# Attention phase: filler writes to a scratch tile interleaved with the Pool engine's row gathers

A Trainium2 kernel in raw Bass, reviewed for correctness before it was run.

## The reference

~~~python
import numpy as np
import jax
import jax.numpy as jnp
def _softmax(x, axis=-1):
    return jax.nn.softmax(x, axis=axis)
def _gelu(x):
    return jax.nn.gelu(x, approximate=True)
def _silu(x):
    return jax.nn.silu(x)
def _sigmoid(x):
    return jax.nn.sigmoid(x)
def _layernorm(x, axis=-1, eps=1e-05):
    m = jnp.mean(x, axis=axis, keepdims=True)
    v = jnp.var(x, axis=axis, keepdims=True)
    return (x - m) / jnp.sqrt(v + eps)
def _scatter_add(tgt, idx, src, axis=0):
    return tgt.at[idx].add(src)
def _segment_sum(src, seg, n):
    return jax.ops.segment_sum(src, seg, n)
kernel_name = 'mk_gnn_preln_d2_gnn_r8_99bfd8'
def setup_inputs(seed: int=0):
    np.random.seed(seed)
    _w = jnp.asarray
    def _rec_inputs():
        import jax
        import jax.numpy as jnp
        _gk = jax.random.key(seed)
        x = 7.22e-05 + 1 * jax.random.normal(jax.random.fold_in(_gk, 1), (6250, 256), jnp.float32)
        src = jax.random.randint(jax.random.fold_in(_gk, 2), (100000,), 0, 6250, jnp.int32)
        dst = jax.random.randint(jax.random.fold_in(_gk, 3), (100000,), 0, 6250, jnp.int32)
        _o = jnp.argsort(dst, stable=True)
        src = src[_o]
        dst = dst[_o]
        edge_attr_128 = 9.41057e-06 + 1 * jax.random.normal(jax.random.fold_in(_gk, 11), (100000, 128), jnp.float32)
        node_vec1 = jax.random.uniform(jax.random.fold_in(_gk, 13), (6250, 1), jnp.float32, 0.0, 0.999973)
        node_vec1_n2 = jax.random.uniform(jax.random.fold_in(_gk, 14), (6250, 1), jnp.float32, 0.0, 0.999973)
        return (x, src, dst, edge_attr_128, node_vec1, node_vec1_n2)
    x, src, dst, edge_attr_128, node_vec1, node_vec1_n2 = _rec_inputs()
    def _L0_gnn_setup():
        import jax, jax.numpy as jnp
        import numpy as np
        import math
        N = 4096
        E = N * 16
        D = 256
        H = 8
        DH = 32
        TD = H * DH
        FFN = 1024
        L = 2
        EPS = 1e-05
        def _layernorm(x, g, b):
            mu = jnp.mean(x, axis=-1, keepdims=True)
            var = jnp.mean(jnp.square(x - mu), axis=-1, keepdims=True)
            return (x - mu) * jax.lax.rsqrt(var + EPS) * g + b
        key = jax.random.key(seed)
        ks = jax.random.split(key, 16)
        w = lambda k, *s: jax.random.normal(k, s, dtype=jnp.float32) * 0.02
        return {'x': jax.random.normal(ks[0], (N, D), dtype=jnp.float32), 'edge_index': jax.random.randint(ks[1], (2, E), 0, N, dtype=jnp.int64).astype(jnp.int32), 'w_in': w(ks[2], D, D), 'b_in': jnp.zeros((D,), jnp.float32), 'ln1_g': jnp.ones((L, D), jnp.float32), 'ln1_b': jnp.zeros((L, D), jnp.float32), 'ln2_g': jnp.ones((L, D), jnp.float32), 'ln2_b': jnp.zeros((L, D), jnp.float32), 'wq': w(ks[3], L, D, TD), 'bq': jnp.zeros((L, TD), jnp.float32), 'wk': w(ks[4], L, D, TD), 'bk': jnp.zeros((L, TD), jnp.float32), 'wv': w(ks[5], L, D, TD), 'bv': jnp.zeros((L, TD), jnp.float32), 'wo': w(ks[6], L, TD, D), 'bo': jnp.zeros((L, D), jnp.float32), 'w1': w(ks[7], L, D, FFN), 'b1': jnp.zeros((L, FFN), jnp.float32), 'w2': w(ks[8], L, FFN, D), 'b2': jnp.zeros((L, D), jnp.float32)}
    _L0_gnn_all = _L0_gnn_setup()
    _L0_gnn_in = {k: v for k, v in _L0_gnn_all.items() if k in ('w_in', 'b_in', 'ln1_g', 'ln1_b', 'ln2_g', 'ln2_b', 'wq', 'bq', 'wk', 'bk', 'wv', 'bv', 'wo', 'bo', 'w1', 'b1', 'w2', 'b2')}
    del _L0_gnn_all
    def _L1_gnn_setup():
        import jax, jax.numpy as jnp
        import numpy as np
        NUM_NODES = 6250
        NUM_EDGES = 200000
        NODE_DIM = 256
        EDGE_DIM = 128
        MAX_IN_DEGREE = 512
        MAX_OUT_DEGREE = 512
        key = jax.random.key(seed)
        ks = jax.random.split(key, 12)
        x = jax.random.normal(ks[0], (NUM_NODES, NODE_DIM), dtype=jnp.float32)
        edge_index = jax.random.randint(ks[1], (2, NUM_EDGES), 0, NUM_NODES, dtype=jnp.int64 if jax.config.read('jax_enable_x64') else jnp.int32)
        edge_attr = jax.random.normal(ks[2], (NUM_EDGES, EDGE_DIM), dtype=jnp.float32)
        voronoi_values = jax.random.uniform(ks[3], (NUM_NODES, 1), dtype=jnp.float32)
        centralities = jax.random.uniform(ks[4], (NUM_NODES, 1), dtype=jnp.float32)
        z_in = jax.random.normal(ks[5], (MAX_IN_DEGREE, NODE_DIM), dtype=jnp.float32)
        z_out = jax.random.normal(ks[6], (MAX_OUT_DEGREE, NODE_DIM), dtype=jnp.float32)
        W_cent = jax.random.normal(ks[7], (1, NODE_DIM), dtype=jnp.float32) * 0.5
        b_cent = jnp.zeros((NODE_DIM,), dtype=jnp.float32)
        W_vor = jax.random.normal(ks[8], (1, NODE_DIM), dtype=jnp.float32) * 0.5
        b_vor = jnp.zeros((NODE_DIM,), dtype=jnp.float32)
        W_sum = jax.random.normal(ks[9], (EDGE_DIM, NODE_DIM), dtype=jnp.float32) * (1.0 / np.sqrt(EDGE_DIM))
        b_sum = jnp.zeros((NODE_DIM,), dtype=jnp.float32)
        return {'x': x, 'edge_index': edge_index, 'edge_attr': edge_attr, 'voronoi_values': voronoi_values, 'centralities': centralities, 'z_in': z_in, 'z_out': z_out, 'W_cent': W_cent, 'b_cent': b_cent, 'W_vor': W_vor, 'b_vor': b_vor, 'W_sum': W_sum, 'b_sum': b_sum}
    _L1_gnn_all = _L1_gnn_setup()
    _L1_gnn_in = {k: v for k, v in _L1_gnn_all.items() if k in ('z_in', 'z_out', 'W_cent', 'b_cent', 'W_vor', 'b_vor', 'W_sum', 'b_sum')}
    del _L1_gnn_all
    return {'x': x, 'src': src, 'dst': dst, 'edge_attr_128': edge_attr_128, 'node_vec1': node_vec1, 'node_vec1_n2': node_vec1_n2, 'L0_gnn_w_in': _L0_gnn_in['w_in'], 'L0_gnn_b_in': _L0_gnn_in['b_in'], 'L0_gnn_ln1_g': _L0_gnn_in['ln1_g'], 'L0_gnn_ln1_b': _L0_gnn_in['ln1_b'], 'L0_gnn_ln2_g': _L0_gnn_in['ln2_g'], 'L0_gnn_ln2_b': _L0_gnn_in['ln2_b'], 'L0_gnn_wq': _L0_gnn_in['wq'], 'L0_gnn_bq': _L0_gnn_in['bq'], 'L0_gnn_wk': _L0_gnn_in['wk'], 'L0_gnn_bk': _L0_gnn_in['bk'], 'L0_gnn_wv': _L0_gnn_in['wv'], 'L0_gnn_bv': _L0_gnn_in['bv'], 'L0_gnn_wo': _L0_gnn_in['wo'], 'L0_gnn_bo': _L0_gnn_in['bo'], 'L0_gnn_w1': _L0_gnn_in['w1'], 'L0_gnn_b1': _L0_gnn_in['b1'], 'L0_gnn_w2': _L0_gnn_in['w2'], 'L0_gnn_b2': _L0_gnn_in['b2'], 'L1_gnn_z_in': _L1_gnn_in['z_in'], 'L1_gnn_z_out': _L1_gnn_in['z_out'], 'L1_gnn_W_cent': _L1_gnn_in['W_cent'], 'L1_gnn_b_cent': _L1_gnn_in['b_cent'], 'L1_gnn_W_vor': _L1_gnn_in['W_vor'], 'L1_gnn_b_vor': _L1_gnn_in['b_vor'], 'L1_gnn_W_sum': _L1_gnn_in['W_sum'], 'L1_gnn_b_sum': _L1_gnn_in['b_sum']}
def reference(x, src, dst, edge_attr_128, node_vec1, node_vec1_n2, L0_gnn_w_in, L0_gnn_b_in, L0_gnn_ln1_g, L0_gnn_ln1_b, L0_gnn_ln2_g, L0_gnn_ln2_b, L0_gnn_wq, L0_gnn_bq, L0_gnn_wk, L0_gnn_bk, L0_gnn_wv, L0_gnn_bv, L0_gnn_wo, L0_gnn_bo, L0_gnn_w1, L0_gnn_b1, L0_gnn_w2, L0_gnn_b2, L1_gnn_z_in, L1_gnn_z_out, L1_gnn_W_cent, L1_gnn_b_cent, L1_gnn_W_vor, L1_gnn_b_vor, L1_gnn_W_sum, L1_gnn_b_sum):
    import jax
    import jax.numpy as jnp
    def _L0_gnn_ref(x, edge_index, w_in, b_in, ln1_g, ln1_b, ln2_g, ln2_b, wq, bq, wk, bk, wv, bv, wo, bo, w1, b1, w2, b2):
        import jax, jax.numpy as jnp
        import numpy as np
        import math
        N = 4096
        E = N * 16
        D = 256
        H = 8
        DH = 32
        TD = H * DH
        FFN = 1024
        L = 2
        EPS = 1e-05
        def _layernorm(x, g, b):
            mu = jnp.mean(x, axis=-1, keepdims=True)
            var = jnp.mean(jnp.square(x - mu), axis=-1, keepdims=True)
            return (x - mu) * jax.lax.rsqrt(var + EPS) * g + b
        n = x.shape[0]
        src0, dst0 = (edge_index[0], edge_index[1])
        deg = jax.ops.segment_sum(jnp.ones_like(src0, jnp.float32), dst0, num_segments=n)
        ar = jnp.arange(n, dtype=src0.dtype)
        src = jnp.concatenate([src0, ar])
        dst = jnp.concatenate([dst0, ar])
        h = x @ w_in + b_in
        scale = 1.0 / math.sqrt(DH)
        for l in range(L):
            xn = _layernorm(h, ln1_g[l], ln1_b[l])
            q = (xn @ wq[l] + bq[l]).reshape(n, H, DH)
            k = (xn @ wk[l] + bk[l]).reshape(n, H, DH)
            v = (xn @ wv[l] + bv[l]).reshape(n, H, DH)
            scores = jnp.einsum('ehd,ehd->eh', q[dst], k[src]) * scale
            m = jax.ops.segment_max(scores, dst, num_segments=n)
            ex = jnp.exp(scores - m[dst])
            z = jax.ops.segment_sum(ex, dst, num_segments=n)
            attn = ex / z[dst]
            agg = jax.ops.segment_sum(attn[:, :, None] * v[src], dst, num_segments=n)
            agg = jnp.where((deg > 0)[:, None, None], agg, 0.0)
            h = h + agg.reshape(n, TD) @ wo[l] + bo[l] * jnp.where(deg > 0, 1.0, 1.0)[:, None] * 0 + agg.reshape(n, TD) @ wo[l] * 0
            h = h - agg.reshape(n, TD) @ wo[l]
            h = h + (agg.reshape(n, TD) @ wo[l] + bo[l]) - bo[l] * 0
            xn2 = _layernorm(h, ln2_g[l], ln2_b[l])
            ffn = jax.nn.gelu(xn2 @ w1[l] + b1[l], approximate=False) @ w2[l] + b2[l]
            h = h + ffn
        return h
    def _L1_gnn_ref(x, edge_index, edge_attr, voronoi_values, centralities, z_in, z_out, W_cent, b_cent, W_vor, b_vor, W_sum, b_sum):
        import jax, jax.numpy as jnp
        import numpy as np
        NUM_NODES = 6250
        NUM_EDGES = 200000
        NODE_DIM = 256
        EDGE_DIM = 128
        MAX_IN_DEGREE = 512
        MAX_OUT_DEGREE = 512
        num_nodes = x.shape[0]
        src = edge_index[0]
        dst = edge_index[1]
        ones = jnp.ones_like(src, dtype=jnp.int32)
        in_deg = jnp.minimum(jax.ops.segment_sum(ones, dst, num_segments=num_nodes), MAX_IN_DEGREE - 1)
        out_deg = jnp.minimum(jax.ops.segment_sum(ones, src, num_segments=num_nodes), MAX_OUT_DEGREE - 1)
        edge_proj = edge_attr @ W_sum + b_sum
        sum3d = jax.ops.segment_sum(edge_proj, src, num_segments=num_nodes)
        cent_term = jax.nn.sigmoid(centralities @ W_cent + b_cent)
        vor_term = jax.nn.sigmoid(voronoi_values @ W_vor + b_vor)
        return x + z_in[in_deg] + z_out[out_deg] + cent_term + vor_term + sum3d
    edge_index = jnp.stack([src, dst])
    h = jnp.maximum(_layernorm(x, axis=-1), 0.0)
    x = x + _L0_gnn_ref(h, edge_index, L0_gnn_w_in, L0_gnn_b_in, L0_gnn_ln1_g, L0_gnn_ln1_b, L0_gnn_ln2_g, L0_gnn_ln2_b, L0_gnn_wq, L0_gnn_bq, L0_gnn_wk, L0_gnn_bk, L0_gnn_wv, L0_gnn_bv, L0_gnn_wo, L0_gnn_bo, L0_gnn_w1, L0_gnn_b1, L0_gnn_w2, L0_gnn_b2)
    h = jnp.maximum(_layernorm(x, axis=-1), 0.0)
    x = x + _L1_gnn_ref(h, edge_index, edge_attr_128, node_vec1, node_vec1_n2, L1_gnn_z_in, L1_gnn_z_out, L1_gnn_W_cent, L1_gnn_b_cent, L1_gnn_W_vor, L1_gnn_b_vor, L1_gnn_W_sum, L1_gnn_b_sum)
    return x
_drawn_inputs = setup_inputs
def setup_inputs(seed=0):
    import zlib
    import numpy as np
    out = dict(_drawn_inputs(seed))
    spreads = {'L0_gnn_b_in': (0.0, 0.1),
     'L0_gnn_ln1_g': (1.0, 0.6),
     'L0_gnn_ln1_b': (0.0, 0.8),
     'L0_gnn_ln2_g': (1.0, 0.6),
     'L0_gnn_ln2_b': (0.0, 0.8),
     'L0_gnn_bq': (0.0, 2.0),
     'L0_gnn_bk': (0.0, 2.0),
     'L0_gnn_bv': (0.0, 0.529),
     'L0_gnn_bo': (0.0, 0.1),
     'L0_gnn_b1': (0.0, 0.468),
     'L0_gnn_b2': (0.0, 0.1),
     'L1_gnn_b_cent': (0.0, 2.0),
     'L1_gnn_b_vor': (0.0, 2.0),
     'L1_gnn_b_sum': (0.0, 0.1)}
    factors = {'node_vec1': 8.0,
     'node_vec1_n2': 8.0,
     'L0_gnn_wq': 8.0,
     'L0_gnn_wk': 8.0,
     'L1_gnn_W_cent': 4.019,
     'L1_gnn_W_vor': 4.273}
    for name, (base, spread) in spreads.items():
        noise = np.random.default_rng([zlib.crc32(name.encode()), seed]).standard_normal(out[name].shape)
        drawn = base * np.exp(spread * noise) if base else spread * noise
        out[name] = jnp.asarray(drawn.astype(out[name].dtype))
    for name, factor in factors.items():
        out[name] = (out[name] * factor).astype(out[name].dtype)
    return out
~~~

## The kernel before

This version passed the check below.

Parts that the change does not touch are left out, as marked.

~~~python
import concourse.bass as bass
from concourse import mybir
from contextlib import ExitStack
f32 = mybir.dt.float32
bf16 = mybir.dt.bfloat16
i32 = mybir.dt.int32
ALU = mybir.AluOpType
ACT = mybir.ActivationFunctionType
AX = mybir.AxisListType
P = 128
N = 6250
E = 100000
D = 256
H = 8
DH = D // H
FF = 1024
L = 2
ED = 128
EPS = 1e-5
SCALE = float(DH) ** -0.5
MAX_DEG = 511
ET = -(-E // P)
LAST = E - 1 - (ET - 1) * P
NT = 50
NTA = NT + 4
NP = NT * P
NPA = NTA * P
PAIRS = NT // 2
PT = ET // 2
GB = 8
UB = 2 * GB
NB = 56
NG = NB * GB
NI = NB * UB
IC = NI // P
RW = P + 1
NBA = 55
BG = NB // H
BK = 32
CW = 2 * BK + P
MW = RW + 3 * P
BIG = 2.0 ** 126
GQ = GB // 2
XW = D + 2 * H + 1
EG = 8
GROUPS = L * NT
YW = ED + 4
TABLES = 4
HELD = 2
PE_AT = GB - 2
FLIGHT = 3
DVE_AT = 2
RING = 3
DUMMY = NP - P
FB = 4
SENTINEL = 1 << 20
# ... lines 57 to 65 left out
def gnn_kernel(nc, x, src_tiles, dst_tiles, src_rows, src_cols, edge_attr, vor_v, cent_v,
               w_in, b_in, ln1_g, ln1_b, ln2_g, ln2_b, wq, bq, wk, bk, wv, bv, wo, bo,
               w1, b1, w2, b2, z_in, z_out, w_cent, b_cent, w_vor, b_vor, w_sum, b_sum, out):
    Hd = nc.dram_tensor("h_scratch", [NPA, D], f32).ap()
    KVd = nc.dram_tensor("kv_scratch", [NPA, 2 * D], f32).ap()
    drel_d = nc.dram_tensor("drel_scratch", [NI * P], bf16).ap()
    key_t = nc.dram_tensor("key_scratch", [NI * P + 2], f32)
    key_d = key_t.ap()
    nt_d = nc.dram_tensor("nt_scratch", [NI], i32).ap()
    src_d = nc.dram_tensor("src_scratch", [P, NI], i32).ap()
    ndrel_d = nc.dram_tensor("ndrel_scratch", [P, NI], f32).ap()
    mask_d = nc.dram_tensor("mask_scratch", [P, NB * MW], bf16).ap()
    chain_d = nc.dram_tensor("chain_scratch", [NB, CW], f32).ap()
    sum_d = [nc.dram_tensor(f"sum_scratch{r}", [NP, YW], f32).ap() for r in range(TABLES)]
    ctx = ExitStack()
    pool = [ctx.enter_context(nc.semaphore(f"sem{n}")) for n in range(96)]
    mask_out = ctx.enter_context(nc.semaphore("mask_out"))
    rows_in = ctx.enter_context(nc.semaphore("rows_in"))
    ring_in = [ctx.enter_context(nc.semaphore(f"ring_in{n}")) for n in range(2 * GB)]
    sc_s = [[ctx.enter_context(nc.semaphore(f"scatter{k}_{r}")) for r in range(TABLES)] for k in range(2)]
    held_s = [ctx.enter_context(nc.semaphore(f"held{r}")) for r in range(TABLES)]
    zi_s = [ctx.enter_context(nc.semaphore(f"z_in{k}")) for k in range(FB)]
    phase = [0]
    def sb(where, name, shape, dt=f32):
        return where.enter_context(nc.sbuf_tensor(f"{name}_{phase[0]}", shape, dt))
    def pb(where, name):
        return where.enter_context(nc.psum_tensor(f"{name}_{phase[0]}", [P, 512], f32))
# ... lines 93 to 96 left out
    with ctx:
# ... lines 98 to 379 left out
        def project(l, held=None, held_dest=None):
            first = l < 0
            known = held is not None
            W = D if first else 3 * D
# ... lines 384 to 492 left out
                                                      scalar2=None, op0=ALU.mult)
                            ins.then_inc(bm, 1)
                            v.wait_ge(bias_mm, 1)
                            v.tensor_tensor(out=bias[:, 0:2 * D], in0=bias[:, 0:2 * D], in1=mma[0][:, 0:2 * D], op=ALU.add)
                            v.tensor_tensor(out=bias[:, 2 * D:W], in0=bias[:, 2 * D:W], in1=mmb[0][:, 0:D],
                                            op=ALU.add).then_inc(wf, 1)
                            for c in range(2):
                                v.tensor_scalar(out=w[:, c, 0:D], in0=w[:, c, 0:D], scalar1=gcol[:, c:c + 1],
                                                scalar2=SCALE, op0=ALU.mult, op1=ALU.mult)
                                ins = v.tensor_scalar(out=w[:, c, D:W], in0=w[:, c, D:W], scalar1=gcol[:, c:c + 1],
                                                      scalar2=None, op0=ALU.mult)
                            ins.then_inc(wf, 1)
                            v.wait_ge(wf, 1)
                            v.tensor_scalar(out=bias[:, 0:D], in0=bias[:, 0:D], scalar1=SCALE, scalar2=None,
                                            op0=ALU.mult).then_inc(bias_ok, 1)
                        else:
                            v.wait_ge(w_in_s, 32)
                        def stats(t, k):
                            v.wait_ge(h_in[k], t * 16 + 16)
                            v.wait_ge(xn_s[k], t)
                            v.bn_stats(out=st[:, k, :], in_=hin[:, k, :]).then_inc(st_s[k], 1)
                            v.wait_ge(st_s[k], t + 1)
                            v.sem_inc(aggr_go, 1)
                            v.bn_aggr(out=mv[:, k, :], in_=st[:, k, :]).then_inc(mv_s[k], 1)
                            v.wait_ge(mv_s[k], t + 1)
                            v.tensor_scalar(out=veps[:, k, :], in0=mv[:, k, 1:2], scalar1=EPS, scalar2=None,
                                            op0=ALU.add).then_inc(ve_s[k], 1)
                        def norm(t, k):
                            if known:
                                n = t * 2 + k
                                v.wait_ge(h_in[k], t * 16 + 16)
                                v.wait_ge(tr_s[k], t)
                                v.tensor_scalar(out=xn[:, k, :], in0=hin[:, k, :],
                                                scalar1=moments[:, bass.ds(n, 1), 0:1].rearrange("p n c -> p (n c)"),
                                                scalar2=scales[:, bass.ds(n, 1)],
                                                op0=ALU.subtract, op1=ALU.mult).then_inc(xn_s[k], 1)
                                return
                            v.wait_ge(rs_s[k], t + 1)
                            v.wait_ge(tr_s[k], t)
                            v.tensor_scalar(out=xn[:, k, :], in0=hin[:, k, :], scalar1=mv[:, k, 0:1],
                                            scalar2=rs[:, k, :], op0=ALU.subtract, op1=ALU.mult).then_inc(xn_s[k], 1)
                        def results(t, k):
                            v.wait_ge(mm_s[k], t + 1)
                            v.wait_ge(kv_out[k], t * 16)
                            if first:
                                v.tensor_tensor(out=res[:, k, :], in0=mma[k][:, 0:D], in1=bias[:, :],
                                                op=ALU.add).then_inc(ev_s[k], 1)
                                return
                            v.tensor_tensor(out=res[:, k, 0:2 * D], in0=mma[k][:, 0:2 * D], in1=bias[:, 0:2 * D], op=ALU.add)
                            v.tensor_tensor(out=res[:, k, 2 * D:W], in0=mmb[k][:, 0:D], in1=bias[:, 2 * D:W],
                                            op=ALU.add).then_inc(ev_s[k], 1)
                            v.wait_ge(ev_s[k], t + 1)
                            v.wait_ge(rd_s[k], t)
                            at = (t * 2 + k) * XW + XW
                            v.tensor_tensor(out=qk[:, k, :], in0=res[:, k, 0:D], in1=res[:, k, D:2 * D],
                                            op=ALU.mult).then_inc(pr_s[k], 1)
                            v.tensor_copy(sums[:, bass.ds(at, D)], res[:, k, 0:D])
                            v.wait_ge(pr_s[k], t + 1)
                            v.tensor_reduce(out=own_t[:, bass.ds((t * 2 + k) * H, H)],
                                            in_=qk[:, k, :].rearrange("p (h d) -> p h d", d=DH),
                                            axis=AX.X, op=ALU.add).then_inc(rd_s[k], 1)
                        if known:
                            v.wait_ge(scales_s, 1)
                            for k in range(2):
                                norm(0, k)
                            with v.Fori(0, PAIRS) as t:
                                norm(t + 1, 0)
                                results(t, 0)
                                norm(t + 1, 1)
                                results(t, 1)
                            return
                        for k in range(2):
                            stats(0, k)
                        for k in range(2):
                            norm(0, k)
                        stats(1, 0)
                        with v.Fori(0, PAIRS) as t:
                            norm(t + 1, 0)
                            stats(t + 1, 1)
                            results(t, 0)
                            norm(t + 1, 1)
                            stats(t + 2, 0)
                            results(t, 1)
                        v.wait_ge(rs_s[0], PAIRS + 2)
                    @block.tensor
                    def _(pe):
                        if not first:
                            pe.wait_ge(bm, 1)
                            for c in range(2):
                                pe.matmul(mma[0][:, 0:2 * D], bmat[:, c, :], w[:, c, 0:2 * D], start=(c == 0), stop=(c == 1))
                            for c in range(2):
                                ins = pe.matmul(mmb[0][:, 0:D], bmat[:, c, :], w[:, c, 2 * D:W], start=(c == 0), stop=(c == 1))
                            ins.then_inc(bias_mm, 1)
                            pe.wait_ge(wf, 2)
                        else:
                            pe.wait_ge(w_in_s, 32)
                        def turn(t, k):
                            pe.wait_ge(xn_s[k], t + 1)
                            pe.wait_ge(xt_s[k], t)
                            for c in range(2):
                                ins = pe.transpose(tp[k][:, c * P:(c + 1) * P], xn[:, k, c * P:(c + 1) * P], ident[:, :])
                            ins.then_inc(tr_s[k], 1)
                        def products(t, k):
                            pe.wait_ge(xt_s[k], t + 1)
                            pe.wait_ge(ev_s[k], t)
                            for c in range(2):
                                ins = pe.matmul(mma[k][:, 0:min(W, 2 * D)], xT[:, k, c * P:(c + 1) * P],
                                                w[:, c, 0:min(W, 2 * D)], start=(c == 0), stop=(c == 1))
                            if not first:
                                for c in range(2):
                                    ins = pe.matmul(mmb[k][:, 0:D], xT[:, k, c * P:(c + 1) * P],
                                                    w[:, c, 2 * D:W], start=(c == 0), stop=(c == 1))
                            ins.then_inc(mm_s[k], 1)
                        for k in range(2):
                            turn(0, k)
                        with pe.Fori(0, PAIRS) as t:
                            products(t, 0)
                            turn(t + 1, 0)
                            products(t, 1)
                            turn(t + 1, 1)
                end_phase()
        def registers(engine, row):
            return nc.values_load_multi_w_load_instructions(
                row, engines=[engine], min_val=0, max_val=NT - 1,
                skip_runtime_bounds_check_because="the table is clamped to NT - 1 and counts from 0")[1]
        def attend(l):
            rounds = [(NBA + 1) // 2, NBA // 2]
            done = [l * 32 * rounds[b] for b in range(2)]
            LAST_N = NBA + 2
            TURN = 2 * RING
            with ExitStack() as ph:
                kv = sb(ph, "kv", [P, RING * UB, 2 * D])
                src_u = sb(ph, "src_u", [P, 2, UB], i32)
                ndrel_u = sb(ph, "ndrel_u", [P, 2, UB])
                drow = sb(ph, "drow", [P, 2, GB * P], bf16)
                masks = sb(ph, "masks", [P, MW], bf16)
                neg_ident = sb(ph, "neg_ident", [P, P])
                chain = sb(ph, "chain", [P, CW])
                hot_q = sb(ph, "hot_q", [P, 2, 4, P])
                hot_s = sb(ph, "hot_s", [P, 2, 4, P])
                prod = sb(ph, "prod", [P, 4, D])
                S = sb(ph, "S", [P, 2, H, UB])
                msg = sb(ph, "msg", [P, 2, 4, XW])
                runs = sb(ph, "runs", [P, 2, P])
                run_l, run_r = runs[:, 0, ::-1], runs[:, 1, :]
                peak = sb(ph, "peak", [P, P])
                ex = sb(ph, "ex", [P, 2, P])
                W = sb(ph, "W", [P, 2, 2 * H, UB])
                ends = sb(ph, "ends", [P, 2, BK])
                left = sb(ph, "left", [P, 2, BK + UB])
                right = sb(ph, "right", [P, BK + 1])
                edges_t = sb(ph, "edges_t", [P, 3, BK])
                own_block = sb(ph, "own_block", [P, H])
                cols = sb(ph, "cols", [P, 8])
                begin, not_first, unit_f, neg_p = cols[:, 0:3], cols[:, 3:6], cols[:, 6:7], cols[:, 7:8]
                top = sb(ph, "top", [P, BK // UB])
                unit_i = sb(ph, "unit_i", [P, 2], i32)
                delta = sb(ph, "delta", [P, BK // UB])
                deltas = sb(ph, "deltas", [P, H])
                scale = sb(ph, "scale", [P, H])
                qe = [ph.enter_context(nc.psum_tensor(f"qe{j}_{l}", [P, 2, 512], f32)) for j in range(2)]
                sum_p = [pb(ph, f"sum_p{j}") for j in range(2)]
                turned = [pb(ph, f"turned{b}") for b in range(2)]
                s = Names(pool)
                consts, dve_ready, pool_go, block_s = s.many(4)
                src_in, ndrel_in, drow_in = s.many(2), s.many(2), s.many(2)
                masks_in, chain_in = s.many(2)
                far_q_s, hot_q_s, far_s_s, hot_s_s = s.many(4)
                q_s, prod_s, red_s, msg_s, wcopy_s, sum_s, add_s = s.many(7)
                scT_s, shift_s, chain_s = s.many(3)
                exp_s, wT_s, w_s, scale_s, rescaled = s.many(5)
                final_s, final_exp = s.many(2)
                CK = 16
                last_mask, in_run, out_run = slice(RW + 2 * P, MW), slice(RW, RW + P), slice(RW + P, RW + 2 * P)
                DVE_E, PE_E = mybir.EngineType.DVE, mybir.EngineType.PE
                def wait(eng, sem, v):
                    if not isinstance(v, int) or v > 0:
                        eng.wait_ge(sem, v)
                def periods(eng, period, first, last):
                    for n in range(first, TURN):
                        period(n, n % 2, n // 2, n % RING)
                    with eng.Fori(1, NBA // TURN) as t:
                        for b in range(TURN):
                            period(t * TURN + b, b % 2, t * RING + b // 2, b % RING)
                    for n in range(NBA // TURN * TURN, last + 1):
                        period(n, n % 2, n // 2, n % RING)
                def has_message(n):
                    return not isinstance(n, int) or 0 <= n - 2 < NBA
                def has_scores(n):
                    return not isinstance(n, int) or n < NBA
                def has_chain(n):
                    return not isinstance(n, int) or 1 <= n <= NBA
                with nc.Block() as block:
                    @block.sync
                    def _(sp):
                        def load_src(n, par):
                            a = src_d[:, bass.ds(n * UB, UB)]
                            wait(sp, prod_s, n * GQ - GQ)
                            sp.dma_start(src_u[:, par, :], a).then_inc(src_in[par], 16)
                        def load_drow(n, f):
                            a = drel_d[bass.ds((n * UB + f * GB) * P, GB * P)].rearrange("(a n) -> a n", a=1).to_broadcast([P, GB * P])
                            wait(sp, far_q_s, n * GQ - GQ + 2 * f + 2)
                            sp.dma_start(drow[:, f, :], a).then_inc(drow_in[f], 16)
                        def period(n, par, t, ring):
                            nxt = not isinstance(n, int) or n + 1 < NBA
                            if nxt:
                                load_src(n + 1, 1 - par)
                                load_drow(n + 1, 0)
                            if not isinstance(n, int) or n > 0:
                                a = ndrel_d[:, bass.ds(n * UB - UB, UB)]
                                wait(sp, far_s_s, n * GQ - 2 * GQ)
                                sp.dma_start(ndrel_u[:, 1 - par, :], a).then_inc(ndrel_in[1 - par], 16)
                            if isinstance(n, int) and n == NBA:
                                return
                            if nxt:
                                load_drow(n + 1, 1)
                            r, c = mask_d[:, bass.ds(n * MW, MW)], chain_d[bass.ds(n, 1), :].to_broadcast([P, CW])
                            wait(sp, chain_s, n * CK)
                            sp.dma_start(masks[:, :], r).then_inc(masks_in, 16)
                            wait(sp, scale_s, n)
                            sp.dma_start(chain[:, :], c).then_inc(chain_in, 16)
                        load_src(0, 0)
                        load_drow(0, 0)
                        load_drow(0, 1)
                        periods(sp, period, 0, NBA)
                        for sem, n in ((masks_in, NBA), (chain_in, NBA), (src_in[0], rounds[0]), (src_in[1], rounds[1]),
                                       (ndrel_in[0], rounds[0]), (ndrel_in[1], rounds[1]), (drow_in[0], NBA), (drow_in[1], NBA)):
                            sp.wait_ge(sem, 16 * n)
                    @block.gpsimd
                    def _(g):
                        g.iota(unit_i[:, 0:1], [[0, 1]], base=0, channel_multiplier=1).then_inc(consts, 1)
                        def period(n, par, t, ring):
                            g.wait_ge(src_in[par], t * 16 + 16)
                            for j in range(GB):
                                if j % 2 == 0:
                                    wait(g, msg_s, n * GQ - RING * GQ + j // 2 + 1)
                                if j >= FLIGHT:
                                    g.wait_ge(ring_in[par * GB + j - FLIGHT], t * 32 + done[par] + 32)
                                elif not isinstance(n, int) or n > 0:
                                    g.wait_ge(ring_in[(1 - par) * GB + GB + j - FLIGHT], (t + par) * 32 + done[1 - par])
                                g.sem_inc(pool_go, 1)
                                for u in (2 * j, 2 * j + 1):
                                    slot = ring * UB + u
                                    g.indirect_dma_start(
                                        out=kv[:, slot, :], out_offset=None, in_=KVd,
                                        in_offset=bass.IndirectOffsetOnAxis(ap=src_u[:, par, u:u + 1], axis=0)
                                    ).then_inc(ring_in[par * GB + j], 16)
                        periods(g, period, 0, NBA - 1)
                        for pair in range(2 * GB):
                            g.wait_ge(ring_in[pair], done[pair // GB] + 32 * rounds[pair // GB])
                    @block.scalar
                    def _(a):
                        a.wait_ge(dve_ready, 4)
                        def hot_for_q(n, q):
                            f, c = q // 2, n * GQ + q
                            hot = hot_q[:, q % 2, :, :].rearrange("p u e -> p (u e)")
                            a.wait_ge(drow_in[f], n * 16 + 16)
                            wait(a, q_s, c - 1)
                            a.activation(hot, drow[:, f, (q % 2) * 4 * P:(q % 2 + 1) * 4 * P], ACT.Abs,
                                         bias=neg_p[:, 0:1]).then_inc(far_q_s, 1)
                            a.wait_ge(far_q_s, c + 1)
                            a.activation(hot, hot, ACT.Relu, bias=ones[:, 0:1], scale=-1.0).then_inc(hot_q_s, 1)
                        def hot_for_sums(m, par, loads, q):
                            c = m * GQ + q
                            hot = hot_s[:, q % 2, :, :].rearrange("p u e -> p (u e)")
                            a.wait_ge(ndrel_in[par], loads * 16)
                            wait(a, sum_s, c - 1)
                            for u in range(4):
                                ins = a.activation(hot_s[:, q % 2, u, :], iota_f[:, :], ACT.Abs,
                                                   bias=ndrel_u[:, par, q * 4 + u:q * 4 + u + 1])
                            ins.then_inc(far_s_s, 1)
                            a.wait_ge(far_s_s, c + 1)
                            a.activation(hot, hot, ACT.Relu, bias=ones[:, 0:1], scale=-1.0).then_inc(hot_s_s, 1)
                        def period(n, par, t, ring):
                            for q in range(GQ):
                                if has_message(n):
                                    c = n * GQ - 2 * GQ + q
                                    a.wait_ge(w_s, n - 1)
                                    wait(a, sum_s, c - 1)
                                    a.activation(msg[:, q % 2, :, D:D + 2 * H],
                                                 W[:, par, :, 4 * q:4 * q + 4].rearrange("p r u -> p u r"),
                                                 ACT.Copy).then_inc(wcopy_s, 1)
                                if q < 2 and has_scores(n):
                                    hot_for_q(n, q + 2)
                                elif q >= 2 and has_scores(n + 1):
                                    hot_for_q(n + 1, q - 2)
                                if q == 1 and has_chain(n):
                                    a.wait_ge(shift_s, n)
                                    wait(a, rescaled, n * 2 - 2)
                                    a.activation(scale[:, :], turned[1 - par][:, 2 * P:2 * P + H], ACT.Exp).then_inc(scale_s, 1)
                                    a.activation(ex[:, 0, :], turned[1 - par][:, 0:P], ACT.Exp).then_inc(exp_s, 1)
                                if q == 2 and has_chain(n):
                                    a.wait_ge(wT_s, n)
                                    wait(a, msg_s, n * GQ - 2 * GQ)
                                    wait(a, wcopy_s, n * GQ - 2 * GQ)
                                    a.activation(W[:, 1 - par, :, :].rearrange("p r u -> p (r u)"), turned[1 - par][:, 0:2 * P],
                                                 ACT.Copy).then_inc(w_s, 1)
                                if q < 3 and has_message(n):
                                    hot_for_sums(n - 2, par, t, q + 1)
                                if q == 3 and has_message(n + 1):
                                    hot_for_sums(n - 1, 1 - par, t + par, 0)
                        hot_for_q(0, 0)
                        hot_for_q(0, 1)
                        periods(a, period, 0, LAST_N)
                        a.wait_ge(final_s, 3)
                        a.activation(kv[:, 3:5, 0:NT * H], kv[:, 1:3, 0:NT * H], ACT.Exp).then_inc(final_exp, 1)
                    @block.vector
                    def _(v):
                        for b in range(2):
                            v.memset(msg[:, b, :, D + 2 * H:XW], 1.0)
                        v.memset(left[:, :, :], -BIG)
                        v.memset(right[:, :], -BIG)
                        v.memset(own_block[:, :], 0.0).then_inc(block_s, 1)
                        v.wait_ge(block_s, 1)
                        for b in range(P // BK):
                            ins = v.memset(own_block[b * BK:b * BK + 1, b * BK // UB:(b + 1) * BK // UB], 1.0)
                        ins.then_inc(block_s, 1)
                        v.memset(begin[:, :], -BIG).then_inc(dve_ready, 1)
                        v.wait_ge(consts, 1)
                        v.tensor_scalar(out=unit_i[:, 1:2], in0=unit_i[:, 0:1], scalar1=UB - 1, scalar2=None,
                                        op0=ALU.bitwise_and)
                        v.tensor_scalar(out=neg_p[:, :], in0=iota_p[:, :], scalar1=-1.0, scalar2=None,
                                        op0=ALU.mult).then_inc(dve_ready, 1)
                        v.wait_ge(dve_ready, 2)
                        v.tensor_copy(unit_f[:, :], unit_i[:, 1:2]).then_inc(dve_ready, 1)
                        v.wait_ge(dve_ready, 3)
                        v.tensor_scalar(out=neg_ident[:, :], in0=ident[:, :], scalar1=-1.0, scalar2=None, op0=ALU.mult)
                        v.tensor_scalar(out=not_first[:, 0:1], in0=unit_f[:, :], scalar1=0.0, scalar2=-BIG,
                                        op0=ALU.is_equal, op1=ALU.mult)
                        v.tensor_scalar(out=not_first[:, 1:2], in0=unit_f[:, :], scalar1=float(UB - 1), scalar2=-BIG,
                                        op0=ALU.is_equal, op1=ALU.mult)
                        v.tensor_scalar(out=not_first[:, 2:3], in0=unit_f[:, :], scalar1=0.0, scalar2=-BIG,
                                        op0=ALU.is_gt, op1=ALU.mult).then_inc(dve_ready, 1)
                        v.wait_ge(dve_ready, 4)
                        def heads(ap):
                            return ap.rearrange("p u (h d) -> p u h d", d=DH)
                        def products(n, par, t, ring, q):
                            for j in (2 * q, 2 * q + 1):
                                v.wait_ge(ring_in[par * GB + j], t * 32 + done[par] + 32)
                            v.wait_ge(q_s, n * GQ + q + 1)
                            wait(v, red_s, n * GQ + q)
                            v.tensor_tensor(out=prod[:, :, :], in0=qe[q % 2][:, :, :].rearrange("p b (u d) -> p (b u) d", d=D),
                                            in1=kv[:, ring * UB + 4 * q:ring * UB + 4 * q + 4, 0:D],
                                            op=ALU.mult).then_inc(prod_s, 1)
                        def scores(n, par, q):
                            v.wait_ge(prod_s, n * GQ + q + 1)
                            wait(v, shift_s, n - 1)
                            v.tensor_reduce(out=S[:, par, :, 4 * q:4 * q + 4].rearrange("p h u -> p u h"),
                                            in_=heads(prod[:, :, :]), axis=AX.X, op=ALU.add).then_inc(red_s, 1)
                        def messages(n, par, ring, q):
                            c = n * GQ - 2 * GQ + q
                            slot = (ring + 1) % RING * UB + 4 * q
                            v.wait_ge(w_s, n - 1)
                            wait(v, sum_s, c - 1)
                            v.tensor_tensor(out=heads(msg[:, q % 2, :, 0:D]), in0=heads(kv[:, slot:slot + 4, D:2 * D]),
                                            in1=turned[par][:, 0:P].rearrange("p (r u) -> p u r", u=UB)[:, 4 * q:4 * q + 4, :]
                                            .unsqueeze(3).to_broadcast([P, 4, H, DH]), op=ALU.mult).then_inc(msg_s, 1)
                        def add(n, q, i, tile):
                            c = n * GB - 2 * GB - DVE_AT + 2 * q + i
                            if i == 0:
                                v.wait_ge(sum_s, n * GQ - 2 * GQ + q)
                            wait(v, add_s, c)
                            at = sums[:, bass.ds(tile * XW, XW)]
                            v.scalar_tensor_tensor(out=at, in0=at, scalar=keep[:, bass.ds(c, 1)], in1=sum_p[i][:, 0:XW],
                                                   op0=ALU.mult, op1=ALU.add).then_inc(add_s, 1)
                        def step(i, k):
                            return i * CK - CK + k
                        def chain_runs(n, par):
                            v.wait_ge(scT_s, n)
                            v.wait_ge(masks_in, n * 16)
                            v.tensor_tensor_scan(run_l, masks[:, 0:P], turned[par][:, 0:P], begin[:, 2:3], ALU.add, ALU.max
                                                 ).then_inc(chain_s, 1)
                            v.tensor_tensor_scan(run_r[:, ::-1], masks[:, 1:RW][:, ::-1], turned[par][:, 0:P][:, ::-1], -BIG,
                                                 ALU.add, ALU.max).then_inc(chain_s, 1)
                            v.wait_ge(chain_s, step(n, 2))
                            v.transpose(ends[:, :, :], runs[:, :, 0:BK]).then_inc(chain_s, 1)
                            wait(v, wT_s, n - 1)
                            v.tensor_tensor(out=ex[:, 1, :], in0=run_l, in1=run_r, op=ALU.max).then_inc(chain_s, 1)
                            v.wait_ge(chain_in, n * 16)
                            v.wait_ge(chain_s, step(n, 3))
                            v.tensor_tensor_scan(left[:, par, 1:BK + 1], chain[:, 0:BK], ends[:, 0, :], -BIG,
                                                 ALU.add, ALU.max).then_inc(chain_s, 1)
                            v.tensor_tensor_scan(right[:, 0:BK][:, ::-1], chain[:, BK:2 * BK][:, ::-1],
                                                 ends[:, 1, ::-1], -BIG, ALU.add, ALU.max).then_inc(chain_s, 1)
                            v.wait_ge(chain_s, step(n, 6))
                            v.transpose(edges_t[:, 0, :], left[:, par, 0:BK]).then_inc(chain_s, 1)
                            v.transpose(edges_t[:, 1, :], right[:, 1:BK + 1]).then_inc(chain_s, 1)
                            v.transpose(edges_t[:, 2, :], left[:, par, UB:UB + BK]).then_inc(chain_s, 1)
                            old = left[:, 1 - par, UB:BK + 1:UB]
                            v.tensor_tensor(out=top[:, :], in0=old, in1=right[:, 0:BK:UB], op=ALU.max).then_inc(chain_s, 1)
                            v.wait_ge(chain_s, step(n, 9))
                            v.tensor_tensor(out=begin[:, :], in0=edges_t[:, :, 0], in1=not_first[:, :],
                                            op=ALU.add).then_inc(chain_s, 1)
                            v.wait_ge(chain_s, step(n, 10))
                            v.tensor_tensor(out=delta[:, :], in0=old, in1=top[:, :], op=ALU.subtract).then_inc(chain_s, 1)
                            v.wait_ge(chain_s, step(n, 11))
                            v.scalar_tensor_tensor(out=ex[:, 0, :], in0=masks[:, in_run], scalar=begin[:, 0:1],
                                                   in1=ex[:, 1, :], op0=ALU.add, op1=ALU.max).then_inc(chain_s, 1)
                            v.wait_ge(chain_s, step(n, 12))
                            v.tensor_tensor(out=deltas[:, :].rearrange("p (b h) -> p b h", h=BK // UB),
                                            in0=delta[:, :].unsqueeze(1).to_broadcast([P, P // BK, BK // UB]),
                                            in1=own_block[:, :].rearrange("p (b h) -> p b h", h=BK // UB),
                                            op=ALU.mult).then_inc(chain_s, 1)
# ... lines 896 to 1018 left out
        def update(l, held=None, held_dest=None):
            FB = FF // P
            with ExitStack() as ph:
# ... lines 1022 to 1065 left out
                PARTS = ((0, 0, 3), (1, 3, 6), (0, 6, EG))
# ... lines 1067 to 1617 left out
def kernel(**inputs):
# ... lines 1619 to 1645 left out
    args = [nc.dram_tensor(f"in_{n}", v.shape, mybir.dt.from_np(v.dtype), kind="ExternalInput").ap()
            for n, v in arrays.items()]
    args.append(nc.dram_tensor("out_0", (NP, D), f32, kind="ExternalOutput").ap())
# ... lines 1649 to 1652 left out
~~~

## The change

The Pool queue in `attend` issues two indirect gathers of K/V rows per ring pair, back to back. The change allocates a small SBUF tile, `spacer`, and clears it on the Pool engine after each gather, so that a short compute instruction separates consecutive descriptor generations. The tile carries no data and nothing reads it, so the phase's results and semaphore counts are meant to stay as they were.

~~~diff
--- before.py
+++ after.py
@@ -644,8 +644,9 @@
                 edges_t = sb(ph, "edges_t", [P, 3, BK])
                 own_block = sb(ph, "own_block", [P, H])
                 cols = sb(ph, "cols", [P, 8])
                 begin, not_first, unit_f, neg_p = cols[:, 0:3], cols[:, 3:6], cols[:, 6:7], cols[:, 7:8]
+                spacer = sb(ph, "spacer", [P, P])
                 top = sb(ph, "top", [P, BK // UB])
                 unit_i = sb(ph, "unit_i", [P, 2], i32)
                 delta = sb(ph, "delta", [P, BK // UB])
                 deltas = sb(ph, "deltas", [P, H])
@@ -736,8 +737,9 @@
                                     g.indirect_dma_start(
                                         out=kv[:, slot, :], out_offset=None, in_=KVd,
                                         in_offset=bass.IndirectOffsetOnAxis(ap=src_u[:, par, u:u + 1], axis=0)
                                     ).then_inc(ring_in[par * GB + j], 16)
+                                    g.memset(spacer[:, :], 0.0)
                         periods(g, period, 0, NBA - 1)
                         for pair in range(2 * GB):
                             g.wait_ge(ring_in[pair], done[pair // GB] + 32 * rounds[pair // GB])
                     @block.scalar
~~~

## The check

The check is the build for the chip, then a run in the instruction-level simulator with its race detector on. The run must end, and the outputs must be finite and agree with the reference within bounds. The ways it can end:

A. it passes
B. a data race: two accesses to the same memory (SBUF, PSUM or DRAM) that nothing orders, a PSUM bank conflict among them
C. a semaphore race: a wait that different increments can meet, or an increment or clear that is not ordered with a wait and can change what the wait sees
D. deadlock or hang: instructions wait on each other for ever, whether the build finds the cycle, the simulator stops, or the run times out
E. NaN or inf turns up in an output or on the way
F. wrong values: finite, but they differ from the reference by more than the check allows
G. a read of memory that was never written or still holds another tile's data, or an access out of bounds
H. the build refuses the kernel: no space, an operand or instruction that the hardware rules do not allow, or a check of the builder such as low-precision accumulation
I. the chip stops the program with an error

## The review, before the run

**What the change touches.** It adds one SBUF tile, `spacer = sb(ph, "spacer", [P, P])`, and one Pool instruction per gather, `g.memset(spacer[:, :], 0.0)`. There is no new semaphore, no new wait and no new reader.

**Space.**
- `spacer` takes 128 × 4 = 512 bytes per partition.
- The visible tiles of `attend` come to about 130 KiB. `kv` is 48 × 512 × 4 = 98304 bytes, `msg` 8736, and `drow`, `hot_q`, `hot_s` and `prod` 4096 each.
- The persistent `sums` adds about 55 KiB, and `keep`, `own_t`, the identity and the iota tiles a few more.
- The Trainium skill's SBUF page gives about 208 KiB usable, so 512 bytes should fit. The hidden persistent tiles leave a small doubt.

**Shape, dtype, engine.** A float32 memset over 128 partitions in SBUF is an ordinary Pool instruction. It touches no PSUM. The size is a multiple of 32 bytes, so later tiles keep their alignment.

**Semaphores.**
- Each gather still ends in `.then_inc(ring_in[par * GB + j], 16)`, two per pair, so each use of a pair adds 32. This matches `t * 32 + done[par] + 32` in the Pool's own wait and in `products`.
- The memset increments nothing, so no count moves and no wait can be met by a different increment.
- `pool_go` is incremented before the two gathers, as before.

**Deadlock.** The memset waits on nothing and cannot block. Pool issues later, but every consumer waits on `ring_in` and every slot reuse waits on `msg_s`. There are 55 × 16 = 880 memsets per layer, far too few to time out.

**Values, NaN, uninitialised reads.** `spacer` is only written, with 0.0. It aliases no live tile, because `sb` holds it for the whole phase. The next phase reuses the bytes after the block and `end_phase()`, like every other tile of `ph`.

**Ordering of the memset against itself.** This is the place that deserves the least trust.
- Every memset writes the same 128 × 128 words.
- For one `j`, the order is gather u = 2j, memset, gather u = 2j+1, memset. No wait lies between those two memsets.
- Across `j` there are waits on `msg_s` and `ring_in`. The memset carries no `.then_inc`, and the gather between two memsets posts only its DMA completion, so no semaphore reports that a memset finished. All 880 writes form a write-after-write chain held only by Pool's program order.

**Is program order enough for the race detector?** The passing code suggests not.
- `v.memset(own_block[:, :], 0.0).then_inc(block_s, 1)` is followed by `v.wait_ge(block_s, 1)` before the same engine writes parts of `own_block`. That wait orders a write after a write on one engine.
- `products` waits on `red_s` before overwriting `prod`, although Vector itself does the reduce that reads it.
- `results` waits on `rd_s[k]` before rewriting `qk`, also Vector against Vector.
- In the visible code, hazards inside one engine other than TensorE are closed by that engine's own semaphore or by a chain through another engine. No elementwise counterexample was found.

The skill's GPSIMD page adds that completion gates whoever waits on an instruction's semaphore and does not hold back the next Pool instruction. On silicon each core rewrites its own 16 partitions with the same zeros, so the bytes come out right. A detector that works from semaphores sees two unordered writes to one tile, already at `n = 0`, `j = 0`. Giving each memset an increment and making the next one wait for it would close the hazard, as would separate destinations.

The remaining way to pass is that the detector accepts program order for two Pool writes to the same partitions.

**Chances.** A 0.31, B 0.60, C 0.01, D 0.02, E 0.005, F 0.005, G 0.01, H 0.03, I 0.01.

Forecast: B

## The result

The version failed with a data race.

~~~text
RaceCondition: Single-core race (core 0)
WRITE(spacer_4) without proper synchronization with prior op WRITE(spacer_4) which is Pool instruction #141, but this WRITE is only synchronized with Pool instructions through #138.
Prior Instruction I-1362 :  PL Memset out=[dt.float32@spacer_4_set:[[128, 128], [1, 128]]] mode=Const constant=0 
Current Instruction I-1366 :  PL Memset out=[dt.float32@spacer_4_set:[[128, 128], [1, 128]]] mode=Const constant=0 
~~~

## The repair

A later version passed the same check. Against the failing version:

~~~diff
--- before.py
+++ after.py
@@ -649,19 +649,19 @@
                 top = sb(ph, "top", [P, BK // UB])
                 unit_i = sb(ph, "unit_i", [P, 2], i32)
                 delta = sb(ph, "delta", [P, BK // UB])
                 deltas = sb(ph, "deltas", [P, H])
                 scale = sb(ph, "scale", [P, H])
                 qe = [ph.enter_context(nc.psum_tensor(f"qe{j}_{l}", [P, 2, 512], f32)) for j in range(2)]
                 sum_p = [pb(ph, f"sum_p{j}") for j in range(2)]
                 turned = [pb(ph, f"turned{b}") for b in range(2)]
                 s = Names(pool)
-                consts, dve_ready, pool_go, block_s = s.many(4)
+                consts, dve_ready, pool_go, block_s, spaced = s.many(5)
                 src_in, ndrel_in, drow_in = s.many(2), s.many(2), s.many(2)
                 masks_in, chain_in = s.many(2)
                 far_q_s, hot_q_s, far_s_s, hot_s_s = s.many(4)
                 q_s, prod_s, red_s, msg_s, wcopy_s, sum_s, add_s = s.many(7)
                 scT_s, shift_s, chain_s = s.many(3)
                 exp_s, wT_s, w_s, scale_s, rescaled = s.many(5)
                 final_s, final_exp = s.many(2)
                 CK = 16
                 last_mask, in_run, out_run = slice(RW + 2 * P, MW), slice(RW, RW + P), slice(RW + P, RW + 2 * P)
@@ -732,19 +732,20 @@
                                 elif not isinstance(n, int) or n > 0:
                                     g.wait_ge(ring_in[(1 - par) * GB + GB + j - FLIGHT], (t + par) * 32 + done[1 - par])
                                 g.sem_inc(pool_go, 1)
                                 for u in (2 * j, 2 * j + 1):
                                     slot = ring * UB + u
                                     g.indirect_dma_start(
                                         out=kv[:, slot, :], out_offset=None, in_=KVd,
                                         in_offset=bass.IndirectOffsetOnAxis(ap=src_u[:, par, u:u + 1], axis=0)
                                     ).then_inc(ring_in[par * GB + j], 16)
-                                    g.memset(spacer[:, :], 0.0)
+                                    wait(g, spaced, n * UB + u)
+                                    g.memset(spacer[:, :], 0.0).then_inc(spaced, 1)
                         periods(g, period, 0, NBA - 1)
                         for pair in range(2 * GB):
                             g.wait_ge(ring_in[pair], done[pair // GB] + 32 * rounds[pair // GB])
                     @block.scalar
                     def _(a):
                         a.wait_ge(dve_ready, 4)
                         def hot_for_q(n, q):
                             f, c = q // 2, n * GQ + q
                             hot = hot_q[:, q % 2, :, :].rearrange("p u e -> p (u e)")
~~~

## Which parts matter

Each of these was run through the same check:

- only the part of the repair at lines 658 to 658 (from `consts, dve_ready, pool_go, block_s = s.many(4)`) of the failing version: failed with a data race, as before

## Why

**The fault.** The failing version issues `g.memset(spacer[:, :], 0.0)` after every gather, always into the same 128 × 128 words. The memset has no `.then_inc`, and no wait for an earlier memset stands in front of it. Nothing in the loop therefore tells that one memset has finished before the next one writes.

Within one `j`, the Pool queue holds this sequence:

1. gather for u = 2j, which increments `ring_in[par * GB + j]` by 16
2. memset of `spacer`
3. gather for u = 2j+1, which increments the same semaphore by 16
4. memset of `spacer`

No wait lies between steps 2 and 4. The increments of the gathers report their own DMAs and say nothing about the memset.

**How the message follows.** Both instructions named are `PL Memset` on `spacer_4`, and both are writes. The prior one is Pool instruction #141, while the current write "is only synchronized with Pool instructions through #138". The checker thus compares what the current write is known to come after, #138, with the earlier writer of the same bytes, #141. Being later in the Pool's program order does not close that gap.

**The repair.** It has three parts that work together:

- `consts, dve_ready, pool_go, block_s, spaced = s.many(5)` takes one more semaphore.
- `g.memset(spacer[:, :], 0.0).then_inc(spaced, 1)` makes each memset report its completion.
- `wait(g, spaced, n * UB + u)` holds the next memset until all earlier ones have reported.

The counts match exactly. `UB` is 16 and `u` runs from 0 to 15 in each period, so n × 16 + u memsets precede the one at (n, u).

- At n = 0, u = 0 the helper `wait` emits nothing, because the value is the integer 0.
- At n = 0, u = 1 it waits for 1.
- At n = 1, u = 0 it waits for 16.
- At n = 54, u = 15 it waits for 879 of 880.

Only the memsets increment `spaced`, so no other increment can meet a wait early. The periods come to 6 unrolled, 48 in the `Fori` and 1 at the end, which is 55 in all.

**What the part run shows.** With only the `s.many(5)` line, the check failed with a data race as before. An unused semaphore orders nothing. The wait and the increment do the work, and the declaration is needed only so that `spaced` exists. No line of the repair is unrelated.

The increment without the wait was not run; by the code it would leave the write unordered. The wait without the increment was not run either; it would stop at n = 0, u = 1 on a value that never comes.

**Cure or silence.** The repair adds a real ordering of each write after the one before it. The bytes written do not depend on that ordering, since every write is the same zero and the code shown never reads `spacer`. Dropping the memset also passes, as the kernel before the change shows.

**Not settled.** The evidence does not show which instruction is #138 or what ordered Pool through it. It also does not tie #141 to a loop trip. Whether one wait per pair would be enough was not run.

## On a chip

Most likely only the checker objects, though no chip run is shown. The Trainium skill's page "GPSIMD Engine Reference" says a core may start the next Pool instruction before other cores finish the last, but each core keeps to its own 16 partitions. By the code, every memset writes the same zeros to the same partitions and nothing shown reads `spacer`, so the bytes end up the same in any order.

## The review in hindsight

The forecast was B, and the cause named was the one the tool reported: two Pool memsets of `spacer` with nothing ordering the second after the first.

The deciding step was to treat the memset's own output as a hazard and ask what reports its completion: "so no semaphore reports that a memset finished". The review then asked whether program order on one engine is enough. It answered from passing code, chiefly `v.memset(own_block[:, :], 0.0).then_inc(block_s, 1)` followed by `v.wait_ge(block_s, 1)`, which orders a write after a write on a single engine.

It also proposed the fix that later passed: an increment on each memset and a wait by the next one.

The 0.31 left on a pass reflected doubt about whether the checker accepts program order for two Pool writes to the same partitions. The run settles that it does not here. The review placed the first clash at `n = 0`, `j = 0`; the message does not confirm the trip.

## What to carry to other kernels

A write-only scratch tile is still a hazard when an engine other than TensorE writes the same bytes more than once with no semaphore wait or explicit drain ordering the writes: here the checker reported write after write on one engine, the Pool, with equal constants. When an instruction is inserted into a loop of hand-synchronised code, ask what orders its second trip after its first, and look for an increment that covers that instruction and a wait on it, or an explicit drain. A neighbouring DMA's completion increment does not stand in for it, and declaring a semaphore without using it orders nothing. Where each write adds one to a semaphore that starts at zero and that nothing else increments, the value to wait for is the number of earlier writes, here `n * UB + u`.
